# Recommender model forward pass: embedding gathers, pairwise products and top MLP

A Trainium2 kernel in raw Bass, and a series of changes to it. Each change is traced through the code, then its result is given.

Each engine runs its own program over 32 blocks of 64 samples, four blocks to a super of 256, with the first and last two trips of `over_supers` unrolled in Python. GpSimd gathers embedding rows, and the tensor, scalar and vector engines normalise, mix and project them and form pairwise products, which the sync engine moves from `zc` to `zs` for the top layers. The `late` functions prepare the top weights during blocks 0 to 7: the vector engine scales and corrects `wz_f`, the scalar engine copies it to `wz_h`, and the vector engine puts the remainder in `wz_l`. The staging tensors `wz_f` and `wfull` are released at allocation time, so `z_h`, `z_l` and later buffers take over their bytes. Only counting semaphores and the order of each engine's queue separate these uses.

## The inputs

The reference program's inputs, by name, type and shape:

~~~text
r_dense_t: float32 [2048, 256]
ids: int32 [2048, 26]
tbl_0: float32 [12500, 64]
tbl_1: float32 [1250, 64]
tbl_2: float32 [125000, 64]
tbl_3: float32 [12500, 64]
tbl_4: float32 [1000, 64]
tbl_5: float32 [12500, 64]
tbl_6: float32 [1000, 64]
tbl_7: float32 [12500, 64]
tbl_8: float32 [125000, 64]
tbl_9: float32 [1000, 64]
tbl_10: float32 [1000, 64]
tbl_11: float32 [1000, 64]
tbl_12: float32 [1000, 64]
tbl_13: float32 [125000, 64]
tbl_14: float32 [12500, 64]
tbl_15: float32 [1250, 64]
tbl_16: float32 [1000, 64]
tbl_17: float32 [1250, 64]
tbl_18: float32 [1250, 64]
tbl_19: float32 [12500, 64]
tbl_20: float32 [12500, 64]
tbl_21: float32 [1000, 64]
tbl_22: float32 [12500, 64]
tbl_23: float32 [1000, 64]
tbl_24: float32 [1250, 64]
tbl_25: float32 [1250, 64]
W_top1: float32 [768, 512]
b_top1: float32 [512]
W_top2: float32 [512, 256]
b_top2: float32 [256]
W_top3: float32 [256, 1]
L0_rec_Wd: float32 [128, 256]
L0_rec_gd: float32 [128]
L0_rec_bd: float32 [128]
L0_rec_Ws: float32 [128, 64]
L0_rec_gs: float32 [128]
L0_rec_bs: float32 [128]
L0_rec_Wsi: float32 [32, 26]
L0_rec_gsi: float32 [32]
L0_rec_bsi: float32 [32]
L0_rec_Wl: float32 [512, 528]
L0_rec_gl: float32 [512]
L0_rec_bl: float32 [512]
~~~

## The kernel

This version passes the check below. Parts that the changes do not touch are left out, as marked.

~~~python
from contextlib import ExitStack
import numpy as np
import concourse.bass as bass
from concourse import mybir
F32 = mybir.dt.float32
F32R = mybir.dt.float32r
I32 = mybir.dt.int32
ALU = mybir.AluOpType
ACT = mybir.ActivationFunctionType
AX = mybir.AxisListType
P = 128
B = 2048
NS = 26
D = 64
E = 128
PR = 32
MAXD = 512
KEEP = 384
DD = 256
H1, H2 = 512, 256
EPS = 1e-5
BLK = 64
TILES = BLK * NS // P
NBLK = B // BLK
SUP = 256
NSUP = B // SUP
GRP = 16
ZC = PR + 2
C0 = 2
LOW = PR // 2
SLOTS = 7
ROW_LO = 3
ROW_HI = 5
SPLIT = LOW * ROW_LO
QS = 8
KT1 = (KEEP + DD) // P
ROWS = sum([12500, 1250, 125000, 12500, 1000, 12500, 1000, 12500, 125000, 1000, 1000, 1000, 1000,
            125000, 12500, 1250, 1000, 1250, 1250, 12500, 12500, 1000, 12500, 1000, 1250, 1250])
def first_sample(t):
    return P * t // NS
def mix_pieces(h):
    out = []
    for t in range(GRP * NS * h // P, (GRP * NS * (h + 1) - 1) // P + 1):
        lo = max(GRP * h, first_sample(t))
        hi = min(GRP * (h + 1) - 1, (P * t + P - 1) // NS)
        out.append((t, lo, hi - lo + 1))
    return out
def dlrm(nc, x_in, out):
    with ExitStack() as ctx:
        def sb(name, shape, dt=F32):
            return ctx.enter_context(nc.sbuf_tensor(name, shape, dt))
        def ps(name):
            return ctx.enter_context(nc.psum_tensor(name, [P, 512], F32))
        def sem(name):
            return ctx.enter_context(nc.semaphore(name))
# ... lines 56 to 78 left out
        b1c, b2c, w3c = vecs[:, 12:16], vecs[:, 16:18], vecs[:, 18:20]
        gq = sb("gq", [P, SLOTS])
        half = sb("half", [P, SLOTS])
        bq = sb("bq", [P, QS])
        wdt = sb("wdt", [P, 2, E])
        wz_h = sb("wz_h", [P, SLOTS, MAXD])
# ... lines 85 to 120 left out
        xb = sb("xb", [P, 2, E])
        xs = sb("xs", [P, SUP])
        xst = sb("xst", [P, 2, 6])
        xmv = sb("xmv", [P, 2, 2])
        xstd = sb("xstd", [P, 2])
        xrs = sb("xrs", [P, 2])
        yrow = sb("yrow", [1, SUP])
        with ExitStack() as staging:
            wz_f = staging.enter_context(nc.sbuf_tensor("wz_f", [P, SLOTS, MAXD], F32))
            wfull = staging.enter_context(nc.sbuf_tensor("wfull", [P, QS, MAXD], F32))
        rest = wfull[:, :, :].rearrange("p s o -> p (s o)")
        w1_f = rest[:, 0:KT1 * H1].rearrange("p (t o) -> p t o", t=KT1)
        w2_f = rest[:, KT1 * H1:KT1 * H1 + 4 * H2].rearrange("p (t o) -> p t o", t=4)
        z_h = sb("z_h", [P, 2, SLOTS, P])
        z_l = sb("z_l", [P, 2, SLOTS, P])
        zt_h, zt_l = sb("zt_h", [P, 3, SUP]), sb("zt_l", [P, 3, SUP])
        h1_h, h1_l = sb("h1_h", [P, 4, SUP]), sb("h1_l", [P, 4, SUP])
        bank_t, bank_g, bank_u = ps("bank_t"), ps("bank_g"), ps("bank_u")
        bank_y = [ps("bank_y0"), ps("bank_y1")]
        bank_z = ps("bank_z")
        bank_h = [ps("bank_h0"), ps("bank_h1")]
        def r(ap):
            return ap.bitcast(F32R)
        ld_ids, ld_small, ld_late, ld_mlp = sem("ld_ids"), sem("ld_small"), sem("ld_late"), sem("ld_mlp")
        ids_ok, idx_ok = sem("ids_ok"), sem("idx_ok")
        rows_in = [sem(f"rows_in{k}") for k in range(4)]
        pre_v, pre_p, pre_a = sem("pre_v"), sem("pre_p"), sem("pre_a")
        late_v, late_a, late_p, part_ok = sem("late_v"), sem("late_a"), sem("late_p"), sem("part_ok")
        ones_ok, gains_ok = sem("ones_ok"), sem("gains_ok")
        turned, embt_ok, grammed, prod_ok = sem("turned"), sem("embt_ok"), sem("grammed"), sem("prod_ok")
        var_ok, vclip_ok, std_ok, rstd_ok, scaled = (
            sem("var_ok"), sem("vclip_ok"), sem("std_ok"), sem("rstd_ok"), sem("scaled"))
        mixed, uh_ok, ul_ok, projected = sem("mixed"), sem("uh_ok"), sem("ul_ok"), sem("projected")
        y_ok, sq_ok, ssum_ok, sstd_ok, srs_ok, t_ok = (
            sem("y_ok"), sem("sq_ok"), sem("ssum_ok"), sem("sstd_ok"), sem("srs_ok"), sem("t_ok"))
        xcol_ok, z_done, zc_ok = sem("xcol_ok"), sem("z_done"), sem("zc_ok")
        zs_in = [sem("zs_in0"), sem("zs_in1")]
        zh_ok = [sem("zh_ok0"), sem("zh_ok1")]
        sx_ok = sem("sx_ok")
        zl_ok = [sem("zl_ok0"), sem("zl_ok1")]
        flat_done, hst_ok, hmv_ok, hstd_ok, hrs_ok, zn_ok = (
            sem("flat_done"), sem("hst_ok"), sem("hmv_ok"), sem("hstd_ok"), sem("hrs_ok"), sem("zn_ok"))
        znt_done, zt_ok, zth_ok, ztl_ok = sem("znt_done"), sem("zt_ok"), sem("zth_ok"), sem("ztl_ok")
        dt_in, dth_ok, dtl_ok = sem("dt_in"), sem("dth_ok"), sem("dtl_ok")
        top1_done, h1_ok, h1h_ok, h1l_ok = sem("top1_done"), sem("h1_ok"), sem("h1h_ok"), sem("h1l_ok")
        top2_done, h2_ok, top3_done, y_out = sem("top2_done"), sem("h2_ok"), sem("top3_done"), sem("y_out")
        dtx_in, x_done, xb_ok, xst_ok, xmv_ok, xstd_ok, xrs_ok, xn_ok, xt_done, xs_ok, sx_done = (
            sem("dtx_in"), sem("x_done"), sem("xb_ok"), sem("xst_ok"), sem("xmv_ok"), sem("xstd_ok"),
            sem("xrs_ok"), sem("xn_ok"), sem("xt_done"), sem("xs_ok"), sem("sx_done"))
        stored = sem("stored")
        N_SMALL = 9
        def after(eng, s, value):
            if not isinstance(value, int) or value > 0:
                eng.wait_ge(s, value)
        def over_supers(eng, body):
            for i in (0, 1):
                body(i, lambda n: 0 <= n < NBLK, lambda m: 0 <= m < NSUP)
            with eng.Fori(2, NSUP) as i:
                body(i, lambda n: True, lambda m: True)
            for i in (NSUP, NSUP + 1):
                body(i, lambda n: 0 <= n < NBLK, lambda m: 0 <= m < NSUP)
        block = ctx.enter_context(nc.Block())
        @block.gpsimd
        def _(pool):
            def copy_indices(n, k):
                pool.tensor_copy(idx[:, k, :], ids[:, bass.ds(TILES * n, TILES)]).then_inc(idx_ok, 1)
            def body(i, blocks, supers):
                for k in range(4):
                    n = 4 * i + k
                    if not blocks(n):
                        continue
                    after(pool, mixed, 2 * n - 6)
                    after(pool, rows_in[(k + 1) % 4], 16 * TILES * (i if k < 3 else i + 1)
                          if blocks(n - 3) else 0)
                    pool.wait_ge(idx_ok, n + 1)
                    if blocks(n + 1):
                        copy_indices(n + 1, (k + 1) % 4)
                    for t in range(TILES):
                        pool.indirect_dma_start(
                            emb[:, k, D * t:D * t + D], None, x_in["tables"],
                            bass.IndirectOffsetOnAxis(ap=idx[:, k, t:t + 1], axis=0),
                        ).then_inc(rows_in[k], 16)
            pool.memset(ids[:, NBLK * TILES:], 0).then_inc(ids_ok, 1)
            pool.wait_ge(ids_ok, 2)
            copy_indices(0, 0)
            over_supers(pool, body)
        @block.sync
        def _(sp):
            sp.dma_start(ids[:, 0:NBLK * TILES], x_in["ids"]).then_inc(ld_ids, 16)
            sp.dma_start(row0[:, :], x_in["row0"]).then_inc(ld_ids, 16)
            sp.dma_start(eye[:, :], x_in["eye"]).then_inc(ld_small, 16)
            sp.dma_start(wt2[0:D, :], x_in["wst"]).then_inc(ld_small, 16)
            sp.dma_start(wt2[D:P, :], x_in["wst"]).then_inc(ld_small, 16)
            sp.dma_start(gsb[:, :], x_in["gs"].partition_broadcast(P)).then_inc(ld_small, 16)
            sp.dma_start(vecs[:, 0:21], x_in["vecs"]).then_inc(ld_small, 16)
            sp.dma_start(wdt[:, :, :], x_in["wdt"]).then_inc(ld_small, 16)
            sp.dma_start(mixrows[:, :, :], x_in["mixrows"]).then_inc(ld_small, 16)
            sp.dma_start(mixmask[:, :, :], x_in["mixmask"]).then_inc(ld_small, 16)
            sp.dma_start(wsib, x_in["wsi"].partition_broadcast(P)).then_inc(ld_small, 16)
            sp.dma_start(wfull[:, :, :], x_in["wfull"]).then_inc(ld_late, 16)
            sp.dma_start(bq[:, :], x_in["bq"]).then_inc(ld_late, 16)
            sp.dma_start(wz_f[:, :, :], x_in["wrows"]).then_inc(ld_late, 16)
            sp.dma_start(gq[:, :], x_in["gq"]).then_inc(ld_late, 16)
            sp.dma_start(half[:, :], x_in["half"]).then_inc(ld_late, 16)
            sp.dma_start(wx_f, x_in["wx"]).then_inc(ld_late, 16)
            sp.dma_start(sel[:, :, :], x_in["sel"]).then_inc(ld_late, 16)
            def move_products(m, h):
                sp.wait_ge(zc_ok, 8 * m + 4 * h + 4)
                after(sp, zl_ok[h], m)
                for j in range(4):
                    low, high = PR * j, PR * j + LOW
                    sp.dma_start(zs[0:SPLIT, h, j], zc[low:low + LOW, h, 0:ROW_LO * SLOTS]
                                 ).then_inc(zs_in[h], 16)
                    sp.dma_start(zs[SPLIT:P, h, j], zc[high:high + LOW, h, 1:1 + ROW_HI * SLOTS]
                                 ).then_inc(zs_in[h], 16)
            def body(i, blocks, supers):
                if supers(i):
                    after(sp, x_done, i)
                    sp.dma_start(dtx[:, :, :], x_in["dense_pos"][:, :, bass.ds(SUP * i, SUP)]
                                 ).then_inc(dtx_in, 16)
                if isinstance(i, int) and i == 0:
                    sp.wait_ge(part_ok, QS)
                    sp.dma_start(w1_f, x_in["w1"]).then_inc(ld_mlp, 16)
                    sp.dma_start(w2_f, x_in["w2"]).then_inc(ld_mlp, 16)
                if supers(i - 2):
                    after(sp, dtl_ok, i - 2)
                    sp.dma_start(dt_f[:, :, :], x_in["dense"][:, :, bass.ds(SUP * i - 2 * SUP, SUP)]
                                 ).then_inc(dt_in, 16)
                if supers(i - 1):
                    move_products(i - 1, 0)
                    move_products(i - 1, 1)
            over_supers(sp, body)
            sp.wait_ge(stored, 16 * NSUP)
        @block.tensor
        def _(pe):
            pe.wait_ge(pre_v, 3)
            pe.transpose(bank_t[:, 0:P], wt2[:, :], eye[:, :]).then_inc(pre_p, 1)
# ... lines 258 to 269 left out
            def gram(n, q):
                pe.wait_ge(embt_ok, 2 * n + q + 1)
                after(pe, prod_ok, 2 * n + q)
                for c in range(4 * q, 4 + 3 * q):
                    whole = c < 6
                    o = P * (c - 4 * q)
                    mm = pe.matmul(bank_g[:, o:o + (P if whole else D)], embt[:, P * c:P * c + P],
                                   gram_w[:, 0 if whole else D:P], start=True, stop=True)
                mm.then_inc(grammed, 1)
            def mix(n, k, q):
# ... lines 280 to 311 left out
            def flat(m, a, slots):
                if slots[0] == 0:
                    pe.wait_ge(zl_ok[a], m + 1)
                    if a == 0:
                        after(pe, h1_ok, 2 * m - 1)
                    else:
                        after(pe, y_out, m)
                for s in slots:
# ... lines 320 to 326 left out
            def turn_z(m, a):
                pe.wait_ge(zn_ok, 2 * m + a + 1)
                for c in range(3):
                    mm = pe.transpose(bank_h[a][:, P * c:P * c + P], zn[:, a, P * c:P * c + P], eye[:, :])
                mm.then_inc(znt_done, 1)
            def top1(m, pair):
                pe.wait_ge(ztl_ok, m + 1)
                pe.wait_ge(dtl_ok, m + 1)
                for c in (2 * pair, 2 * pair + 1):
                    o = bank_h[pair][:, SUP * (c % 2):SUP * (c % 2) + SUP]
                    w = slice(P * c, P * c + P)
                    for t in range(KT1):
                        hi = zt_h[:, t, :] if t < 3 else dt_h[:, t - 3, :]
                        lo = zt_l[:, t, :] if t < 3 else dt_l[:, t - 3, :]
                        pe.matmul(o, r(w1_h[:, t, w]), r(hi), start=(t == 0), stop=False)
                        pe.matmul(o, r(w1_l[:, t, w]), r(hi), start=False, stop=False)
# ... lines 343 to 354 left out
            def top3(m):
                pe.wait_ge(h2_ok, m + 1)
                for c in range(2):
                    mm = pe.matmul(bank_h[1][0:1, 0:SUP], w3c[:, c:c + 1], h2[:, c, :],
                                   start=(c == 0), stop=(c == 1))
                mm.then_inc(top3_done, 1)
            def dense_x(m, n):
                pe.wait_ge(dtx_in, 16 * (m + 1))
                pe.wait_ge(embt_ok, 2 * n + 1)
                for a in range(2):
                    for c in range(2):
                        mm = pe.matmul(bank_t[:, E * a:E * a + E], dtx[:, c, P * a:P * a + P],
                                       wdt[:, c, :], start=(c == 0), stop=(c == 1))
                mm.then_inc(x_done, 1)
            def turn_x(m, n):
                pe.wait_ge(xn_ok, 2 * m + 2)
                pe.wait_ge(embt_ok, 2 * n + 1)
                for a in range(2):
                    mm = pe.transpose(bank_t[:, P * a:P * a + P], xb[:, a, :], eye[:, :])
                mm.then_inc(xt_done, 1)
            def sum_x(m, n):
                pe.wait_ge(xs_ok, m + 1)
                pe.wait_ge(embt_ok, 2 * n + 1)
                for j in range(4):
                    mm = pe.matmul(bank_t[PR * j:PR * j + PR, 0:SUP // 4], ones[:, :],
                                   xs[:, :].rearrange("p (g j) -> p j g", j=4)[:, j, :],
                                   start=True, stop=True)
                mm.then_inc(sx_done, 1)
            def late(n):
                if n == 2:
                    pe.wait_ge(late_v, 2)
                    pe.matmul(bank_h[0][:, :], sel[:, 0, :], part, start=True, stop=True)
                    pe.matmul(bank_h[1][:, :], sel[:, 1, :], part, start=True, stop=True).then_inc(late_p, 1)
                if n == 3:
                    pe.wait_ge(late_v, 3)
                    pe.matmul(bank_h[0][:, :], sel[:, 2, :], part, start=True, stop=True)
                    pe.matmul(bank_h[1][:, :], sel[:, 3, :], wx_f, start=True, stop=True).then_inc(late_p, 1)
                if n == 6:
                    pe.wait_ge(late_v, 5)
                if n == 7:
                    pe.wait_ge(late_v, 7)
            def body(i, blocks, supers):
                for k in range(4):
                    n = 4 * i + k
                    if isinstance(i, int):
                        late(n)
                    if blocks(n):
                        turn(i, n, k, 0)
                    if blocks(n - 3):
                        products(n - 3, (k - 3) % 2, 1)
                    if blocks(n - 2):
                        project(n - 2, 0)
                        project(n - 2, 1)
                    if k == 3 and supers(i - 2):
                        top3(i - 2)
                    if blocks(n):
                        gram(n, 0)
                    if blocks(n - 2):
                        mix(n - 2, (k - 2) % 4, 1)
                    if k == 0 and supers(i):
                        dense_x(i, n)
                    if k == 0 and supers(i - 2):
                        flat(i - 2, 1, range(3, SLOTS))
                    if k == 1 and supers(i):
                        turn_x(i, n)
                    if k == 1 and supers(i - 2):
                        top1(i - 2, 0)
                    if k == 2 and supers(i):
                        sum_x(i, n)
                    if k == 2 and supers(i - 1):
                        flat(i - 1, 0, range(0, 5))
                    if blocks(n):
                        if k == 0 and supers(i):
                            pe.wait_ge(xb_ok, i + 1)
                        if k == 1 and supers(i):
                            pe.wait_ge(xs_ok, i + 1)
                        if k == 2 and supers(i):
                            pe.wait_ge(sx_ok, i + 1)
                        turn(i, n, k, 1)
                    if blocks(n - 2):
                        products(n - 2, k % 2, 0)
                        project(n - 2, 2)
                        project(n - 2, 3)
                    if blocks(n):
                        gram(n, 1)
                    if blocks(n - 1):
                        mix(n - 1, (k - 1) % 4, 0)
                    if k == 0 and supers(i - 2):
                        turn_z(i - 2, 1)
                    if k == 1 and supers(i - 2):
                        top1(i - 2, 1)
                    if k == 2 and supers(i - 1):
                        flat(i - 1, 0, range(5, SLOTS))
                    if k == 2 and supers(i - 2):
                        top2(i - 2)
                    if k == 3 and supers(i - 1):
                        turn_z(i - 1, 0)
                        flat(i - 1, 1, range(0, 3))
            over_supers(pe, body)
        @block.scalar
        def _(act):
            A = nc.scalar.activation
# ... lines 457 to 462 left out
            def rows_out(n, q):
                act.wait_ge(turned, 2 * n + q + 1)
                after(act, grammed, 2 * n + q - 1)
                w = P * (4 - q)
                act.copy(embt[:, 512 * q:512 * q + w], bank_t[:, 0:w]).then_inc(embt_ok, 1)
# ... lines 468 to 474 left out
            def mixed_hi(n, q):
                act.wait_ge(mixed, 2 * n + q + 1)
                after(act, projected, 4 * n + 2 * q - 2)
                act.copy(r(u_h[:, q, :]), bank_u[:, :]).then_inc(uh_ok, 1)
            def squares(n, k, q):
                act.wait_ge(y_ok, 4 * n + 2 * q + 2)
                after(act, ssum_ok, 2 * n + q)
                A(sq[:, :, :], tt[:, k, 32 * q:32 * q + 32, ZC - PR:ZC], ACT.Square).then_inc(sq_ok, 1)
            def root_s(n, q):
                act.wait_ge(ssum_ok, 2 * n + q + 1)
                A(sstd[:, q, :], ssum[:, q, :], ACT.Sqrt, bias=epsc[:, 0:1], scale=1.0 / PR
                  ).then_inc(sstd_ok, 1)
            def xcol(m, n, k, part4):
                act.wait_ge(xs_ok, m + 1)
                after(act, z_done, 2 * n - 2)
                act.copy(tt[:, k, :, 0], xs[:, BLK * part4:BLK * part4 + BLK]).then_inc(xcol_ok, 1)
            def relu1(m, pair):
# ... lines 492 to 494 left out
                for c in (2 * pair, 2 * pair + 1):
                    ins = A(h1_f[:, c, :], bank_h[pair][:, SUP * (c % 2):SUP * (c % 2) + SUP],
                            ACT.Relu, bias=b1c[:, c:c + 1])
                ins.then_inc(h1_ok, 1)
            def h1_hi(m):
                after(act, top2_done, m)
                act.wait_ge(h1_ok, 2 * m + 2)
                act.copy(r(h1_h[:, :, :]), h1_f[:, :, :]).then_inc(h1h_ok, 1)
            def relu2(m):
                act.wait_ge(top2_done, m + 1)
                for c in range(2):
                    ins = A(h2[:, c, :], bank_h[1][:, SUP * c:SUP * c + SUP], ACT.Relu,
                            bias=b2c[:, c:c + 1])
                ins.then_inc(h2_ok, 1)
            def store_y(m):
                act.wait_ge(top3_done, m + 1)
                after(act, stored, 16 * m)
                act.copy(yrow[:, :], bank_h[1][0:1, 0:SUP]).then_inc(y_out, 1)
                act.wait_ge(y_out, m + 1)
                act.dma_start(out[:, bass.ds(SUP * m, SUP)], yrow[:, :]).then_inc(stored, 16)
            def root_h(m, a):
                act.wait_ge(hmv_ok, 2 * m + a + 1)
                A(hstd[:, a:a + 1], hmv[:, a, 1:2], ACT.Sqrt, bias=epsc[:, 0:1]).then_inc(hstd_ok, 1)
            def gains_z(m, a):
# ... lines 519 to 521 left out
                for c in range(3):
                    ins = A(zt_f[:, c, P * a:P * a + P], bank_h[a][:, P * c:P * c + P], ACT.Identity,
                            scale=glc[:, c:c + 1], bias=blc[:, c:c + 1])
                ins.then_inc(zt_ok, 1)
            def zt_hi(m):
                act.wait_ge(zt_ok, 2 * m + 2)
                after(act, top1_done, 2 * m)
                act.copy(r(zt_h[:, :, :]), zt_f[:, :, :]).then_inc(zth_ok, 1)
            def dt_hi(m):
                act.wait_ge(dt_in, 16 * (m + 1))
                after(act, top1_done, 2 * m)
                act.copy(r(dt_h[:, :, :]), dt_f[:, :, :]).then_inc(dth_ok, 1)
            def z_hi(m, a):
                act.wait_ge(zs_in[a], 8 * 16 * (m + 1))
                after(act, flat_done, 2 * m + a - 1)
                act.copy(r(z_h[:, a, :, :].rearrange("p s (j g) -> p s j g", j=4)),
                         zs[:, a].rearrange("p j s g -> p s j g")).then_inc(zh_ok[a], 1)
            def x_out(m):
                act.wait_ge(x_done, m + 1)
                after(act, xt_done, m)
                act.copy(xb[:, :, :].rearrange("p a e -> p (a e)"), bank_t[:, 0:2 * E]).then_inc(xb_ok, 1)
            def root_x(m):
                act.wait_ge(xmv_ok, m + 1)
                A(xstd[:, :], xmv[:, :, 1], ACT.Sqrt, bias=epsc[:, 0:1]).then_inc(xstd_ok, 1)
            def gains_x(m):
                act.wait_ge(xt_done, m + 1)
                after(act, sx_done, m)
                after(act, xcol_ok, 4 * m)
                A(xs[:, :], bank_t[:, 0:SUP], ACT.Identity, scale=gdcol, bias=bdcol).then_inc(xs_ok, 1)
            def sum_x_out(m):
                act.wait_ge(sx_done, m + 1)
                after(act, zs_in[1], 8 * 16 * m)
                act.copy(zc[:, :, 0, :], bank_t[:, 0:SUP // 4].rearrange("p (h g) -> p h g", h=2)
                         ).then_inc(sx_ok, 1)
            def root_e(n):
                act.wait_ge(vclip_ok, n + 1)
                A(std[:, :], var[:, :], ACT.Sqrt).then_inc(std_ok, 1)
            def scale_e(n, k, tiles):
                act.wait_ge(rstd_ok, n + 1)
                for t in tiles:
                    ins = act.mul(emb[:, k, D * t:D * t + D], emb[:, k, D * t:D * t + D], rstd[:, t:t + 1])
                if tiles[-1] in (6, TILES - 1):
                    ins.then_inc(scaled, 1)
            def late(n):
                if n == 4:
                    act.wait_ge(late_v, 4)
                    act.copy(r(wz_h[:, :, :]), wz_f[:, :, :]).then_inc(late_a, 1)
                if n == 5:
                    act.wait_ge(late_v, 5)
                if n == 6:
                    act.wait_ge(ld_mlp, 32)
                    act.copy(r(w1_h[:, :, :]), w1_f).then_inc(late_a, 1)
                    act.copy(r(w2_h[:, :, :]), w2_f).then_inc(late_a, 1)
                if n == 7:
                    act.wait_ge(late_v, 7)
            def body(i, blocks, supers):
                for k in range(4):
                    n = 4 * i + k
                    m2 = i - 1 if k < 2 else i
                    m3 = i - 1 if k < 3 else i
                    if isinstance(i, int):
                        late(n)
                    if blocks(n - 2):
                        xcol(m2, n - 2, k % 2, (k - 2) % 4)
                    if blocks(n):
                        rows_out(n, 0)
                    if k == 3 and supers(i - 2):
                        relu2(i - 2)
                    if k == 2 and supers(i - 2):
                        relu1(i - 2, 1)
                    if blocks(n - 1):
                        root_e(n - 1)
                    if blocks(n - 3):
                        products_out(m3, n - 3, (k - 3) % 4, 1)
                    if k == 1 and supers(i - 2):
                        gains_z(i - 2, 1)
                        zt_hi(i - 2)
                    if k == 3 and supers(i - 1):
                        z_hi(i - 1, 1)
                    if blocks(n - 2):
                        squares(n - 2, k % 2, 0)
                    if k == 0 and supers(i):
                        x_out(i)
# ... lines 605 to 646 left out
        def _(dve):
            TT = dve.tensor_tensor
# ... lines 649 to 653 left out
            dve.memset(zc[:, :, 1, :], 1.0)
            dve.memset(tt[:, :, :, 1:2], 1.0).then_inc(ones_ok, 1)
            dve.wait_ge(ld_ids, 32)
            drawn = ids[:, 0:NBLK * TILES].rearrange("p (b t) -> p b t", t=TILES)
            TT(drawn, drawn,
               row0[:, :].unsqueeze(1).broadcast_to([P, NBLK, TILES]), ALU.add).then_inc(ids_ok, 1)
            dve.wait_ge(ld_small, 16 * N_SMALL)
            dve.wait_ge(ones_ok, 1)
            dve.tensor_reduce(small[:, 0:1], wt2[:, :], AX.X, ALU.add).then_inc(pre_v, 1)
            dve.wait_ge(pre_v, 1)
            dve.tensor_scalar(small[:, 1:2], small[:, 0:1], 1.0 / E, None, ALU.mult).then_inc(pre_v, 1)
            dve.wait_ge(pre_v, 2)
            dve.tensor_scalar(wt2[:, :], wt2[:, :], small[:, 1:2], None, ALU.subtract).then_inc(pre_v, 1)
            dve.wait_ge(pre_v, 3)
            TT(proj_f[:, :], wt2[:, :], gsb[:, :], ALU.mult).then_inc(pre_v, 1)
            dve.wait_ge(pre_v, 4)
            for a in range(2):
                s = slice(D * a, D * a + D)
                ins = dve.tensor_copy(r(proj_h[s, a, :]), proj_f[s, :])
            ins.then_inc(pre_v, 1)
            dve.wait_ge(pre_v, 5)
            for a in range(2):
                s = slice(D * a, D * a + D)
                TT(r(proj_l[s, a, :]), proj_f[s, :], proj_h[s, a, :], ALU.subtract)
            dve.tensor_reduce(small[:, 2:2 + TILES], mixrows[:, :, :], AX.X, ALU.add).then_inc(pre_v, 1)
            dve.wait_ge(pre_v, 6)
            dve.scalar_tensor_tensor(out=mixrows[:, :, :],
                                     in0=small[:, 2:2 + TILES].unsqueeze(2).broadcast_to([P, TILES, PR]),
                                     scalar=-1.0 / PR, in1=mixrows[:, :, :], op0=ALU.mult, op1=ALU.add
                                     ).then_inc(pre_v, 1)
            dve.wait_ge(pre_v, 7)
            for s in range(6):
                TT(mix_w[:, :, s, :], mixrows[:, :, :],
                   mixmask[:, :, s:s + 1].broadcast_to([P, TILES, PR]), ALU.mult)
            dve.tensor_reduce(cvec[:, :], wsib, AX.X, ALU.add).then_inc(pre_v, 1)
            dve.wait_ge(pre_v, 8)
            dve.tensor_reduce(small[:, 16:17], cvec[:, :], AX.X, ALU.add).then_inc(pre_v, 1)
            dve.wait_ge(pre_v, 9)
            dve.scalar_tensor_tensor(out=biasc[:, :], in0=small[:, 16:17].broadcast_to([P, PR]),
                                     scalar=-1.0 / PR, in1=cvec[:, :], op0=ALU.mult, op1=ALU.add
                                     ).then_inc(pre_v, 1)
            dve.wait_ge(pre_v, 10)
            dve.tensor_scalar(biasc[:, :], biasc[:, :], bscol, None, ALU.mult).then_inc(pre_v, 1)
            dve.wait_ge(pre_v, 11)
            def late(n):
                if n in (0, 1):
                    if n == 0:
                        dve.wait_ge(ld_late, 16 * 7)
                        dve.tensor_scalar(part, wfull[:, 0, :], bq[:, 0:1], None, ALU.mult
                                          ).then_inc(part_ok, 1)
                    for s in range(1, 4) if n == 0 else range(4, QS):
                        dve.wait_ge(part_ok, s)
                        dve.scalar_tensor_tensor(out=part, in0=wfull[:, s, :], scalar=bq[:, s:s + 1],
                                                 in1=part, op0=ALU.mult, op1=ALU.add).then_inc(part_ok, 1)
                if n == 1:
                    dve.tensor_scalar(small[:, 18:19], bpcol, E / 2.0, None, ALU.mult)
                    dve.tensor_scalar(sel[:, 0:2, :], sel[:, 0:2, :], gpcol, None, ALU.mult)
                    dve.tensor_scalar(sel[:, 3, :], sel[:, 3, :], bpcol, None, ALU.mult)
                    TT(gq[:, :], gq[:, :], half[:, :], ALU.mult).then_inc(late_v, 1)
                    dve.wait_ge(late_v, 1)
                    dve.tensor_scalar(sel[:, 2, :], sel[:, 2, :], small[:, 18:19], None, ALU.mult)
                    dve.wait_ge(part_ok, QS)
                    dve.tensor_scalar(gq[:, :], gq[:, :], growcol, None, ALU.mult).then_inc(late_v, 1)
                if n == 2:
                    dve.wait_ge(late_v, 2)
                    for s in range(SLOTS):
                        ins = dve.tensor_scalar(wz_f[:, s, :], wz_f[:, s, :], gq[:, s:s + 1], None, ALU.mult)
                    ins.then_inc(gains_ok, 1)
                    dve.wait_ge(gains_ok, 1)
                    dve.wait_ge(late_p, 1)
                    TT(wz_f[:, 2, :], wz_f[:, 2, :], bank_h[0][:, :], ALU.add)
                    TT(wz_f[:, 3, :], wz_f[:, 3, :], bank_h[1][:, :], ALU.add).then_inc(late_v, 1)
                if n == 3:
                    dve.wait_ge(late_p, 2)
                    TT(wz_f[:, 1, :], wz_f[:, 1, :], bank_h[0][:, :], ALU.add)
                    TT(wz_f[:, 0, :], wz_f[:, 0, :], bank_h[1][:, :], ALU.add).then_inc(late_v, 1)
                if n == 4:
                    dve.wait_ge(late_a, 1)
                    TT(r(wz_l[:, :, :]), wz_f[:, :, :], wz_h[:, :, :], ALU.subtract).then_inc(late_v, 1)
                if n == 6:
                    dve.wait_ge(late_a, 3)
                    TT(r(w1_l[:, :, :]), w1_f, w1_h[:, :, :], ALU.subtract).then_inc(late_v, 1)
                    TT(r(w2_l[:, :, :]), w2_f, w2_h[:, :, :], ALU.subtract).then_inc(late_v, 1)
            def sum_s(n, q):
                dve.wait_ge(sq_ok, 2 * n + q + 1)
                dve.tensor_reduce(ssum[:, q, :], sq[:, :, :], AX.X, ALU.add).then_inc(ssum_ok, 1)
            def scale_t(n, k, q):
                dve.wait_ge(sstd_ok, 2 * n + q + 1)
                dve.reciprocal(srs[:, q, :], sstd[:, q, :]).then_inc(srs_ok, 1)
                dve.wait_ge(srs_ok, 2 * n + q + 1)
                y = tt[:, k, 32 * q:32 * q + 32, ZC - PR:ZC]
                TT(y, y, srs[:, q, :].unsqueeze(2).broadcast_to([P, 2 * GRP, PR]), ALU.mult
                   ).then_inc(t_ok, 1)
            def mixed_lo(n, q):
                dve.wait_ge(uh_ok, 2 * n + q + 1)
                TT(r(u_l[:, q, :]), bank_u[:, :], u_h[:, q, :], ALU.subtract).then_inc(ul_ok, 1)
            def add_bias(n, k, h):
                dve.wait_ge(projected, 4 * n + h + 1)
                after(dve, z_done, 2 * n - 2)
                TT(tt[:, k, GRP * h:GRP * h + GRP, ZC - PR:ZC],
                   bank_y[h % 2][:, :].rearrange("p (b v) -> p b v", v=PR),
                   biasc[:, :].unsqueeze(1).broadcast_to([P, GRP, PR]), ALU.add).then_inc(y_ok, 1)
            def times_e(n, k, q):
                dve.wait_ge(grammed, 2 * n + q + 1)
                a, b = 512 * q, min(512 * (q + 1), TILES * D)
                TT(prod[:, a:b], bank_g[:, 0:b - a], emb[:, k, a:b], ALU.mult).then_inc(prod_ok, 1)
            def reduce_e(n):
                dve.wait_ge(prod_ok, 2 * n + 2)
                dve.tensor_reduce(var[:, :], prod[:, :].rearrange("p (t d) -> p t d", d=D), AX.X,
                                  ALU.add).then_inc(var_ok, 1)
                dve.wait_ge(var_ok, n + 1)
                dve.tensor_scalar(var[:, :], var[:, :], 0.0, EPS, ALU.max, ALU.add).then_inc(vclip_ok, 1)
            def inverse_e(n):
                dve.wait_ge(std_ok, n + 1)
                dve.reciprocal(rstd[:, :], std[:, :]).then_inc(rstd_ok, 1)
            def stats_x(m):
                dve.wait_ge(xb_ok, m + 1)
                for a in range(2):
                    ins = dve.bn_stats(xst[:, a, :], xb[:, a, :])
                ins.then_inc(xst_ok, 1)
                dve.wait_ge(ones_ok, 1)
                dve.wait_ge(xst_ok, m + 1)
                for a in range(2):
                    ins = dve.bn_aggr(xmv[:, a, :], xst[:, a, :])
                ins.then_inc(xmv_ok, 1)
            def norm_x(m):
                dve.wait_ge(xstd_ok, m + 1)
                dve.reciprocal(xrs[:, :], xstd[:, :]).then_inc(xrs_ok, 1)
                dve.wait_ge(xrs_ok, m + 1)
                for a in range(2):
                    dve.tensor_scalar(xb[:, a, :], xb[:, a, :], xmv[:, a, 0:1], xrs[:, a:a + 1],
                                      ALU.subtract, ALU.mult).then_inc(xn_ok, 1)
            def stats_h(m, a):
                dve.wait_ge(flat_done, 2 * m + a + 1)
                dve.bn_stats(hst[:, a, :], bank_h[a][:, :]).then_inc(hst_ok, 1)
                dve.wait_ge(ones_ok, 1)
                dve.wait_ge(hst_ok, 2 * m + a + 1)
                dve.bn_aggr(hmv[:, a, :], hst[:, a, :]).then_inc(hmv_ok, 1)
            def norm_h(m, a):
# ... lines 793 to 796 left out
                dve.tensor_scalar(zn[:, a, :], bank_h[a][:, 0:KEEP], hmv[:, a, 0:1],
                                  hrs[:, a:a + 1], ALU.subtract, ALU.mult).then_inc(zn_ok, 1)
            def h1_lo(m):
                dve.wait_ge(h1h_ok, m + 1)
                TT(r(h1_l[:, :, :]), h1_f[:, :, :], h1_h[:, :, :], ALU.subtract).then_inc(h1l_ok, 1)
            def zt_lo(m):
                dve.wait_ge(zth_ok, m + 1)
                TT(r(zt_l[:, :, :]), zt_f[:, :, :], zt_h[:, :, :], ALU.subtract).then_inc(ztl_ok, 1)
            def dt_lo(m):
                dve.wait_ge(dth_ok, m + 1)
                TT(r(dt_l[:, :, :]), dt_f[:, :, :], dt_h[:, :, :], ALU.subtract).then_inc(dtl_ok, 1)
            def z_lo(m, a):
                dve.wait_ge(zh_ok[a], m + 1)
                TT(r(z_l[:, a, :, :].rearrange("p s (j g) -> p s j g", j=4)),
                   zs[:, a].rearrange("p j s g -> p s j g"),
                   z_h[:, a, :, :].rearrange("p s (j g) -> p s j g", j=4), ALU.subtract
                   ).then_inc(zl_ok[a], 1)
            def body(i, blocks, supers):
                for k in range(4):
                    n = 4 * i + k
                    if blocks(n - 3):
                        scale_t(n - 3, (k - 3) % 2, 1)
                    if blocks(n - 2):
                        mixed_lo(n - 2, 0)
                    if blocks(n - 1):
                        reduce_e(n - 1)
                    if blocks(n - 2):
                        add_bias(n - 2, k % 2, 0)
                    if blocks(n - 1):
                        inverse_e(n - 1)
                    if blocks(n - 2):
                        add_bias(n - 2, k % 2, 1)
                    if k == 1 and supers(i - 2):
                        dt_lo(i - 2)
                        zt_lo(i - 2)
                    if k == 3 and supers(i - 1):
                        z_lo(i - 1, 1)
                    if blocks(n - 2):
                        sum_s(n - 2, 0)
                    if blocks(n):
                        times_e(n, k, 0)
                    if blocks(n - 2):
                        scale_t(n - 2, k % 2, 0)
                        mixed_lo(n - 2, 1)
                    if k == 0 and supers(i):
                        stats_x(i)
                    if k == 0 and supers(i - 2):
                        stats_h(i - 2, 1)
                    if k == 1 and supers(i - 1):
                        z_lo(i - 1, 0)
                    if k == 2 and supers(i - 2):
                        h1_lo(i - 2)
                    if k == 3 and supers(i - 1):
                        stats_h(i - 1, 0)
                    if blocks(n - 2):
                        add_bias(n - 2, k % 2, 2)
                        add_bias(n - 2, k % 2, 3)
                    if k == 0 and supers(i):
                        norm_x(i)
                    if k == 0 and supers(i - 2):
                        norm_h(i - 2, 1)
                    if k == 3 and supers(i - 1):
                        norm_h(i - 1, 0)
                    if blocks(n - 2):
                        sum_s(n - 2, 1)
                    if blocks(n):
                        times_e(n, k, 1)
                    if isinstance(i, int):
                        late(n)
            over_supers(dve, body)
def order():
    g, j = np.divmod(np.arange(SUP), 4)
    return (SUP * np.arange(NSUP)[:, None] + P * (g // 32) + 32 * j + g % 32).reshape(-1)
def kernel(**inputs):
    import concourse.bacc as bacc
# ... lines 872 to 881 left out
    pair = np.where(p == q, wl.shape[0] - 1, hi * (hi - 1) // 2 + lo)
    wfull = wl[pair].reshape(PR, 4, QS, MAXD).transpose(1, 0, 2, 3).reshape(P, QS, MAXD)
    part, slot = np.meshgrid(np.arange(P), np.arange(SLOTS), indexing="ij")
    low = part < SPLIT
# ... lines 886 to 892 left out
    half = np.where(mixed & ((vec < LOW) == (other < LOW)), 0.5, 1.0).astype(np.float32)
    gq = np.where(mixed, g["L0_rec_gsi"][other], np.float32(1.0))
    wx = np.zeros((P, MAXD), np.float32)
    wx[0:PR] = wl[of_x]
    sel = np.zeros((P, 4, P), np.float32)
    for v in range(PR):
        row_v = ROW_LO * v if v < LOW else SPLIT + ROW_HI * (v - LOW)
        sel[v::PR, 0 if v >= LOW else 1, row_v] = 1.0
        sel[v::PR, 2, 0] = 1.0
        sel[v, 3, 0] = 1.0
# ... lines 903 to 905 left out
    def tiles_of(w):
        return w.reshape(w.shape[0] // P, P, w.shape[1]).transpose(1, 0, 2)
    def cols(v, n):
        return v.reshape(n, P).T
    def four(v):
        return np.tile(v, 4)[:, None]
    def by_quadrant(v):
        return np.repeat(v.reshape(4, QS), PR, axis=0)
    vecs = [g["L0_rec_gs"][:, None], g["L0_rec_gd"][:, None], g["L0_rec_bd"][:, None],
            four(g["L0_rec_gsi"]), four(g["L0_rec_bsi"]), g["L0_rec_bs"][:, None],
            cols(g["L0_rec_gl"][0:KEEP], 3), cols(g["L0_rec_bl"][0:KEEP], 3),
            cols(g["b_top1"], 4), cols(g["b_top2"], 2), cols(g["W_top3"][:, 0], 2),
            g["L0_rec_gsi"][vec[:, 0]][:, None]]
    arrays = {
        "tables": np.concatenate(tables, axis=0),
# ... lines 921 to 927 left out
        "mixrows": g["L0_rec_Wsi"].T[row % NS],
        "mixmask": (row // NS - first[None, :])[:, :, None] == np.arange(6),
        "wsi": g["L0_rec_Wsi"],
        "wfull": wfull,
        "wrows": wrows,
        "half": half,
        "wx": wx,
        "gq": gq,
        "bq": by_quadrant(g["L0_rec_bsi"]),
        "sel": sel,
# ... lines 938 to 945 left out
    for name, a in arrays.items():
        a = np.ascontiguousarray(a)
        feed[f"in_{name}"] = a
        aps[name] = nc.dram_tensor(f"in_{name}", a.shape, mybir.dt.from_np(a.dtype), kind="ExternalInput").ap()
    out = nc.dram_tensor("out_y", (1, B), F32, kind="ExternalOutput").ap()
# ... lines 951 to 954 left out
~~~

## The check

Each version is built for the chip and then run in the instruction-level simulator with its race detector on. The run must end, and the outputs must be finite and agree with the reference within bounds. A version can fail by a data race (a PSUM bank conflict among them), a semaphore race, a deadlock, NaN or inf, wrong values, a read of memory that it has not written, or a refusal by the build. The simulator fills memory that was never written with NaN and refuses most reads of bytes that still belong to an earlier tile.

## Change 1, to the kernel above

~~~diff
--- before.py
+++ after.py
@@ -381,17 +381,17 @@
                                    start=True, stop=True)
                 mm.then_inc(sx_done, 1)
             def late(n):
-                if n == 2:
+                if n == 3:
                     pe.wait_ge(late_v, 2)
                     pe.matmul(bank_h[0][:, :], sel[:, 0, :], part, start=True, stop=True)
                     pe.matmul(bank_h[1][:, :], sel[:, 1, :], part, start=True, stop=True).then_inc(late_p, 1)
-                if n == 3:
+                if n == 4:
                     pe.wait_ge(late_v, 3)
                     pe.matmul(bank_h[0][:, :], sel[:, 2, :], part, start=True, stop=True)
                     pe.matmul(bank_h[1][:, :], sel[:, 3, :], wx_f, start=True, stop=True).then_inc(late_p, 1)
                 if n == 6:
                     pe.wait_ge(late_v, 5)
-                if n == 7:
+                if n == 8:
                     pe.wait_ge(late_v, 7)
             def body(i, blocks, supers):
                 for k in range(4):
@@ -563,17 +563,13 @@
                 if tiles[-1] in (6, TILES - 1):
                     ins.then_inc(scaled, 1)
             def late(n):
-                if n == 4:
+                if n == 5:
                     act.wait_ge(late_v, 4)
                     act.copy(r(wz_h[:, :, :]), wz_f[:, :, :]).then_inc(late_a, 1)
-                if n == 5:
-                    act.wait_ge(late_v, 5)
-                if n == 6:
+                if n == 7:
                     act.wait_ge(ld_mlp, 32)
                     act.copy(r(w1_h[:, :, :]), w1_f).then_inc(late_a, 1)
                     act.copy(r(w2_h[:, :, :]), w2_f).then_inc(late_a, 1)
-                if n == 7:
-                    act.wait_ge(late_v, 7)
             def body(i, blocks, supers):
                 for k in range(4):
                     n = 4 * i + k
@@ -696,16 +692,16 @@
             dve.tensor_scalar(biasc[:, :], biasc[:, :], bscol, None, ALU.mult).then_inc(pre_v, 1)
             dve.wait_ge(pre_v, 11)
             def late(n):
-                if n in (0, 1):
-                    if n == 0:
+                if n in (1, 2):
+                    if n == 1:
                         dve.wait_ge(ld_late, 16 * 7)
                         dve.tensor_scalar(part, wfull[:, 0, :], bq[:, 0:1], None, ALU.mult
                                           ).then_inc(part_ok, 1)
-                    for s in range(1, 4) if n == 0 else range(4, QS):
+                    for s in range(1, 4) if n == 1 else range(4, QS):
                         dve.wait_ge(part_ok, s)
                         dve.scalar_tensor_tensor(out=part, in0=wfull[:, s, :], scalar=bq[:, s:s + 1],
                                                  in1=part, op0=ALU.mult, op1=ALU.add).then_inc(part_ok, 1)
-                if n == 1:
+                if n == 2:
                     dve.tensor_scalar(small[:, 18:19], bpcol, E / 2.0, None, ALU.mult)
                     dve.tensor_scalar(sel[:, 0:2, :], sel[:, 0:2, :], gpcol, None, ALU.mult)
                     dve.tensor_scalar(sel[:, 3, :], sel[:, 3, :], bpcol, None, ALU.mult)
@@ -714,7 +710,7 @@
                     dve.tensor_scalar(sel[:, 2, :], sel[:, 2, :], small[:, 18:19], None, ALU.mult)
                     dve.wait_ge(part_ok, QS)
                     dve.tensor_scalar(gq[:, :], gq[:, :], growcol, None, ALU.mult).then_inc(late_v, 1)
-                if n == 2:
+                if n == 3:
                     dve.wait_ge(late_v, 2)
                     for s in range(SLOTS):
                         ins = dve.tensor_scalar(wz_f[:, s, :], wz_f[:, s, :], gq[:, s:s + 1], None, ALU.mult)
~~~

The change moves most steps of the `late` functions on the tensor, scalar and vector engines one block later, leaves the vector engine's last three where they were, and drops the scalar engine's two bare waits on `late_v`. Two things are to be checked: whether the vector engine's `late_p` and `late_a` waits can all be met, and whether `z_hi` writes `z_h` only after `wz_f` is last read.

`late(n)` is the last call of a vector block. `late_p` reaches 2 at the head of tensor block 4, behind `pe.wait_ge(late_v, 3)`, which the first `n == 3` vector step raises; in tensor block 3, `gram(3, 1)` needs `prod_ok` at 7, from `times_e(3, 0)`, ahead of `late(3)`. `late_a` reaches 1 and 3 at the heads of scalar blocks 5 and 7. Before them, `root_e` needs `vclip_ok` at 4 and 6 and `squares` needs `y_ok` at 10 and 18, all raised ahead of `late(4)` and `late(6)`. The vector waits are met.

`z_h` and `z_l`, 7168 bytes each per partition, fill the 14336 bytes of `wz_f`, last read by the `wz_l` subtraction in vector block 4. In the kernel above, `act.wait_ge(late_v, 5)` at the head of scalar block 5 kept `z_hi(0, 0)` behind that read, so the call follows that head. Ahead of any `z_hi` there, `root_e(4)` waits for `vclip_ok` at 5, raised in vector block 5 by `reduce_e(4)`. The Trainium skill's PSUM page calls the VectorE queue strict FIFO, so the read precedes the write. The waits for `late_v` at 7 go too, the tensor engine's among them, since `late` never sees n at 8. `zt_hi(0)`, which overwrites bytes of `w1_f`, stands behind `root_e(8)` in scalar block 9, and `top1(0, 0)`, which reads `w1_l`, waits for `ztl_ok` at 1; both wait on vector block 9, after `late(6)`.

Verdict: it passes the check.

Result: the version passed the check.

## Change 2, on top of change 1

~~~diff
--- before.py
+++ after.py
@@ -146,7 +146,7 @@
         rows_in = [sem(f"rows_in{k}") for k in range(4)]
         pre_v, pre_p, pre_a = sem("pre_v"), sem("pre_p"), sem("pre_a")
         late_v, late_a, late_p, part_ok = sem("late_v"), sem("late_a"), sem("late_p"), sem("part_ok")
-        ones_ok, gains_ok = sem("ones_ok"), sem("gains_ok")
+        ones_ok = sem("ones_ok")
         turned, embt_ok, grammed, prod_ok = sem("turned"), sem("embt_ok"), sem("grammed"), sem("prod_ok")
         var_ok, vclip_ok, std_ok, rstd_ok, scaled = (
             sem("var_ok"), sem("vclip_ok"), sem("std_ok"), sem("rstd_ok"), sem("scaled"))
@@ -563,13 +563,17 @@
                 if tiles[-1] in (6, TILES - 1):
                     ins.then_inc(scaled, 1)
             def late(n):
-                if n == 5:
+                if n == 4:
                     act.wait_ge(late_v, 4)
                     act.copy(r(wz_h[:, :, :]), wz_f[:, :, :]).then_inc(late_a, 1)
-                if n == 7:
+                if n == 5:
+                    act.wait_ge(late_v, 5)
+                if n == 6:
                     act.wait_ge(ld_mlp, 32)
                     act.copy(r(w1_h[:, :, :]), w1_f).then_inc(late_a, 1)
                     act.copy(r(w2_h[:, :, :]), w2_f).then_inc(late_a, 1)
+                if n == 7:
+                    act.wait_ge(late_v, 7)
             def body(i, blocks, supers):
                 for k in range(4):
                     n = 4 * i + k
@@ -713,20 +717,18 @@
                 if n == 3:
                     dve.wait_ge(late_v, 2)
                     for s in range(SLOTS):
-                        ins = dve.tensor_scalar(wz_f[:, s, :], wz_f[:, s, :], gq[:, s:s + 1], None, ALU.mult)
-                    ins.then_inc(gains_ok, 1)
-                    dve.wait_ge(gains_ok, 1)
+                        dve.tensor_scalar(wz_f[:, s, :], wz_f[:, s, :], gq[:, s:s + 1], None, ALU.mult)
                     dve.wait_ge(late_p, 1)
                     TT(wz_f[:, 2, :], wz_f[:, 2, :], bank_h[0][:, :], ALU.add)
                     TT(wz_f[:, 3, :], wz_f[:, 3, :], bank_h[1][:, :], ALU.add).then_inc(late_v, 1)
-                if n == 3:
+                if n == 4:
                     dve.wait_ge(late_p, 2)
                     TT(wz_f[:, 1, :], wz_f[:, 1, :], bank_h[0][:, :], ALU.add)
                     TT(wz_f[:, 0, :], wz_f[:, 0, :], bank_h[1][:, :], ALU.add).then_inc(late_v, 1)
-                if n == 4:
+                if n == 5:
                     dve.wait_ge(late_a, 1)
                     TT(r(wz_l[:, :, :]), wz_f[:, :, :], wz_h[:, :, :], ALU.subtract).then_inc(late_v, 1)
-                if n == 6:
+                if n == 7:
                     dve.wait_ge(late_a, 3)
                     TT(r(w1_l[:, :, :]), w1_f, w1_h[:, :, :], ALU.subtract).then_inc(late_v, 1)
                     TT(r(w2_l[:, :, :]), w2_f, w2_h[:, :, :], ALU.subtract).then_inc(late_v, 1)
~~~

The change moves the scalar engine's `late` copies one block earlier, restores its two bare `late_v` waits, moves the vector engine's last three `late` steps one block later and removes `gains_ok`. Two things are to be checked: whether the scaled `wz_f` slots are complete before the `bank_h` additions read them, and whether each scalar-engine `late_v` wait can be met without work queued behind it.

The loop of seven `dve.tensor_scalar` calls writes `wz_f` slots 0 to 6 and now raises no semaphore. The next wait is `dve.wait_ge(late_p, 1)`. The tensor engine raises `late_p` after `pe.wait_ge(late_v, 2)`, and that count comes from the `growcol` multiply on `gq` in vector block 2, before the loop. So the wait orders nothing written by the loop, and the addition into `wz_f[:, 2, :]` reads slot 2 with no semaphore behind its write: a race. The Trainium skill's VectorE page says one intervening op removes the stale read it measured; slots 3 to 6 intervene, so that stale read is not expected on a chip, and the rule broken here is the detector's.

At the head of scalar block 4, `act.wait_ge(late_v, 4)` needs the step at the end of vector block 4. Ahead of that step, `times_e(4, 0)` waits for `grammed` at 9, `gram(4, 0)` for `embt_ok` at 9, and `rows_out(4, 0)`, which raises it, is queued behind the scalar wait. That circle is a second fault, but it stops the vector engine in block 4; the unordered read comes at the end of block 3.

Verdict: it fails with a data race.

Result: the version failed with a data race.

~~~text
RaceCondition: Single-core race (core 0)
READ(wz_f) without proper synchronization with prior op WRITE(wz_f) which is DVE instruction #91, but this READ is only synchronized with DVE instructions through #86.
Prior Instruction I-4000 : DVE TensorScalarPtr out=[dt.float32@wz_f_set+1024:[[3584, 128], [1, 512]]] in=[dt.float32@wz_f_set+1024:[[3584, 128], [1, 512]], dt.float32@gq_set+2:[[7, 128], [1, 1]]] op0=AluOpType.mult reverse0=False op1=AluOpType.bypass reverse1=False apply_transpose=False is_tensor_scalar_addr=False is_scalar_tensor_tensor=False is_tensor_tensor_scan=False negate_second_output=False 
Current Instruction I-4006 : DVE TensorTensor wait:S[late_p]>=1 out=[dt.float32@wz_f_set+1024:[[3584, 128], [1, 512]]] in=[dt.float32@wz_f_set+1024:[[3584, 128], [1, 512]], dt.float32@bank_h0_set:[[512, 128], [1, 512]]] op=AluOpType.add 
~~~

## Change 3, to the kernel above

~~~diff
--- before.py
+++ after.py
@@ -563,17 +563,13 @@
                 if tiles[-1] in (6, TILES - 1):
                     ins.then_inc(scaled, 1)
             def late(n):
-                if n == 4:
+                if n == 5:
                     act.wait_ge(late_v, 4)
                     act.copy(r(wz_h[:, :, :]), wz_f[:, :, :]).then_inc(late_a, 1)
-                if n == 5:
-                    act.wait_ge(late_v, 5)
-                if n == 6:
+                if n == 7:
                     act.wait_ge(ld_mlp, 32)
                     act.copy(r(w1_h[:, :, :]), w1_f).then_inc(late_a, 1)
                     act.copy(r(w2_h[:, :, :]), w2_f).then_inc(late_a, 1)
-                if n == 7:
-                    act.wait_ge(late_v, 7)
             def body(i, blocks, supers):
                 for k in range(4):
                     n = 4 * i + k
~~~

The change moves the scalar engine's copies into `wz_h`, `w1_h` and `w2_h` one block later and drops its two bare waits on `late_v`. Two things are to be checked: whether the vector engine's `late_a` waits can be met without work queued behind them, and whether `wz_f` is last read for `wz_l` before `z_hi` writes `z_h`.

In vector blocks 0 to 7 `late(n)` is the last call. `late_a` reaches 1 at the head of scalar block 5, after `act.wait_ge(late_v, 4)`, a count raised at the end of vector block 3. In scalar block 4, `root_e(3)` needs `vclip_ok` at 4 and `squares` needs `y_ok` at 10, both raised in vector block 4 ahead of `late(4)`. `late_a` reaches 3 at the head of scalar block 7; block 6 needs 6 and 18, raised ahead of `late(6)`, and `ld_mlp` needs only `part_ok` at 8, from vector block 1. Neither `late_a` wait depends on work behind it.

The `wz_l` subtraction at the end of vector block 4 is the last read of `wz_f`, whose bytes `z_h` and `z_l` share. The removed `act.wait_ge(late_v, 5)`, at the head of scalar block 5, kept `z_hi(0, 0)` behind that read, so the call follows that head. There `root_e(4)` comes before any `z_hi` and waits for `vclip_ok` at 5, which `reduce_e(4)` raises in vector block 5. By the Trainium skill's PSUM page VectorE's queue is strict FIFO, so the subtraction comes first. The removed wait for 7 kept `zt_h`, which lies over `w1_f`, behind `late(6)`; `zt_hi(0)`, in scalar block 9, follows `root_e(8)`, which waits on vector block 9.

Verdict: it passes the check.

Result: the version passed the check.
